# A change to a kernel

A Trainium2 kernel in raw Bass. Each change is traced through the code before it is run; then its result is given, and at the end why.

## The inputs

The reference program's inputs, by name, type and shape:

~~~text
x: float32 [2, 1024, 640]
ctx_768: float32 [2, 2048, 384]
L0_xattn_Wq: float32 [640, 640]
L0_xattn_Wk: float32 [384, 640]
L0_xattn_Wv: float32 [384, 640]
L0_xattn_Wq_ca: float32 [4, 640]
L0_xattn_Wk_ca: float32 [384, 640]
L0_xattn_Wv_ca: float32 [384, 640]
L0_xattn_Wout: float32 [640, 640]
L0_xattn_b_out: float32 [640]
~~~

## The kernel

This version passes the check below. Parts that the changes do not touch are left out, as marked.

~~~python
from contextlib import ExitStack
import concourse.bass as bass
from concourse import mybir
import numpy as np
F32 = mybir.dt.float32
F32R = mybir.dt.float32r
ALU = mybir.AluOpType
ACT = mybir.ActivationFunctionType
AX = mybir.AxisListType.X
P = 128
B, SQ, HID = 2, 1024, 640
SKV, CD, NT = 2048, 384, 4
SK = SKV - NT
NH = 8
D = HID // NH
SCALE = float(D) ** -0.5
MC, KC = HID // P, CD // P
HT = NH * NT
K3 = 3 * HT
CH = 512
HALF = HID // 2
KT = SKV // P
LASTK = SK - (KT - 1) * P
ST = SQ // P
G = B * NH
DA = D + 1
# ... lines 27 to 34 stand in the diff
PIECES = (2, 3, 2, 3, 3, 2, 3, 3, 2, 3, 3, 3)
POOL_T = (4,)
SPLIT_AT = 1
def gather_index():
    return np.linspace(0, CD - 1, SQ).astype(np.int64)
def products(a, b):
    return ((a[0], b[0]), (a[0], b[1]), (a[1], b[0]))
class Scope:
    def __init__(self, nc, stack):
        self.nc, self.stack = nc, stack
    def sb(self, name, shape, dt=F32):
        return self.stack.enter_context(self.nc.sbuf_tensor(name, shape, dt))
    def place_before(self, name, shape, dt=F32):
        with self.nc.sbuf_tensor(name, shape, dt) as t:
            return t
    def psum(self, name, shape, dt=F32):
        return self.stack.enter_context(self.nc.psum_tensor(name, shape, dt))
# ... lines 52 to 58 stand in the diff
        self.kb = [sb("kb0", [P, SKV], F32R)]
        self.qb = [sb("qb0", [P, SQ], F32R)]
        self.v_f = sb("v_f", [P, 1, KT * D])
        self.v_s = [self.split_values(s, 0)]
        self.one = sb("one", [P, 1])
        self.mpart = sb("mpart", [P, 2, ST, SKV // CH])
        self.mtop = sb("mtop", [P, 2, ST])
        self.mneg = sb("mneg", [P, 2, ST], F32R)
        self.mx_ps = None
        self.qk_in = [sem(f"at_qk_in{p}") for p in range(2)]
        self.qkb_in = [sem(f"at_qkb_in{p}") for p in range(2)]
        self.neg_in = [sem(f"at_neg_in{p}") for p in range(2)]
        self.v_in, self.vh_done, self.v_split = sem("at_v_in"), sem("at_v_hi"), sem("at_v_split")
# ... lines 72 to 78 stand in the diff
        self.o_act = sem("at_o_act")
        self.den_in = [sem(f"at_den_in{p}") for p in range(2)]
        self.rden_done = [sem(f"at_rden{p}") for p in range(2)]
        self.rden_out, self.rbc_in, self.norm_done = sem("at_rden_out"), sem("at_rbc_in"), sem("at_norm")
        self.hs_out = [sem(f"at_hs_out{p}") for p in range(2)]
    @staticmethod
    def split_values(s, p):
        return s.sb(f"v_hi{p}", [P, KT, DA], F32R), s.sb(f"v_lo{p}", [P, KT, DA], F32R)
    def second(self, s):
# ... lines 88 to 94 stand in the diff
        pool.wait_ge(self.kb_ones, p + 1)
        pool.memset(self.v_s[p][0][:, :, D:DA].bitcast(F32), 1.0).then_inc(self.v_ones, 1)
        pool.memset(self.v_s[p][1][:, :, D:DA].bitcast(F32), 0.0).then_inc(self.v_ones, 1)
    def load_a(self, sp, scratch, i, p):
        r = lambda off, n: bass.ds((2 * i + p) * D + off, n)
        f = lambda x: x.bitcast(F32)
        for dst, src in (
            (f(self.qa[p][0:D, :]), scratch["qh"][r(0, D), :]),
            (f(self.qa[p][D:P, :]), scratch["qh"][r(0, LO_A), :]),
            (f(self.ka[p][0:D, :]), scratch["kh"][r(0, D), :]),
# ... lines 105 to 134 left out
    def score_piece(self, pe, i, p, k):
# ... lines 136 to 140 left out
        if k >= 2 or not isinstance(i, int) or i or p:
            pe.wait_ge(self.mx_done, n - 1)
        pe.matmul(self.mx_ps[k % 2][:, 0:w], self.qa[p][:, qt:SQ:ST], self.ka[p][:, c * CH:c * CH + w],
                  start=True, stop=True).then_inc(self.mx_full, 1)
    def max_piece(self, dve, i, p, k):
# ... lines 146 to 149 left out
        dve.tensor_reduce(self.mpart[:, p, qt, c:c + 1], self.mx_ps[k % 2][:, 0:w], AX, ALU.max
                          ).then_inc(self.mx_done, 1)
    def top(self, dve, i, p):
        g = 2 * i + p
        dve.wait_ge(self.mx_done, (g + 1) * MXN)
# ... lines 155 to 161 left out
    def spread(self, eng, scratch, i, p):
# ... lines 163 to 171 left out
        eng.dma_start(self.rbc[:, None, :], scratch["rden"][None, bass.ds(g, 1), :].to_broadcast([D, 1, SQ])
                      ).then_inc(self.rbc_in, 16)
    def normalise(self, pool, g, p):
        pool.wait_ge(self.rbc_in, g * 16 + 32)
        pool.tensor_tensor(self.o_raw[p][0:D, :], self.o_raw[p][0:D, :], self.rbc[:], ALU.mult
                           ).then_inc(self.norm_done, 1)
        pool.wait_ge(self.norm_done, g + 2)
    def put(self, eng, scratch, g, p):
        eng.wait_ge(self.norm_done, g + 2)
        eng.dma_start(scratch["hs"][bass.ds(g * D, D), :], self.o_raw[p][0:D, :]).then_inc(self.hs_out[p], 16)
# ... lines 182 to 200 stand in the diff
        ctx_hi, ctx_lo = s.sem("pj_ctx_hi"), s.sem("pj_ctx_lo")
        x_in, x_hi, x_lo = s.sem("pj_x_in"), s.sem("pj_x_hi"), s.sem("pj_x_lo")
        full, hi_done, done = s.sem("pj_full"), s.sem("pj_hi"), s.sem("pj_done")
        ring_out = [outer.sem(f"pj_ring_out{i}") for i in range(RING)]
        v_out = [outer.sem(f"pj_v_out{i}") for i in range(2)]
        w_in = [s.sem(f"pj_w_in{n}") for n in range(4)]
        ctx0_in, x0_in = s.sem("pj_ctx0_in"), s.sem("pj_x0_in")
        w_hi, w_lo = s.sem("pj_w_hi"), s.sem("pj_w_lo")
        ca_in, ca_hi, ca_lo = s.sem("pj_ca_in"), s.sem("pj_ca_hi"), s.sem("pj_ca_lo")
        top_done = s.sem("pj_top_done")
        flat = v_t[:].rearrange("p a h t d -> p (a h t d)")
        n_k = KC * HID
# ... lines 213 to 226 left out
        NJ = len(jobs)
# ... lines 228 to 230 left out
        last = {(kind, c): n for n, (kind, c, _) in enumerate(jobs)}
        last_m = last["m", 0]
# ... lines 233 to 237 left out
        assert NR % RING == 0
        ctxT = d["ctxT"].rearrange("b (m p) s -> p b m s", p=P)
        xT = d["xT"].rearrange("b (m p) s -> p b m s", p=P)
        with nc.Block() as block:
            @block.gpsimd
            def _(pool):
                pool.sem_inc(ctx_lo, 2)
                pool.sem_inc(x_lo, 1)
                pool.sem_inc(ca_lo, 1)
                pool.memset(u_all[K3:K3 + 1, :].bitcast(F32), 1.0).then_inc(kept["u_ones"], 1)
# ... lines 248 to 260 stand in the diff
                        if c == 1:
                            pool.wait_ge(w_lo, len(stages))
                            pool.wait_ge(ca_lo, b + 1)
                            pool.dma_start(ca_f[0:K3, None, 0:NH * CD], d["caBD"].rearrange("b k n -> k b n")
                                           [:, bass.ds(b, 1), :]).then_inc(ca_in, 16)
            @block.sync
            def _(sp):
                for n, (name, stage) in enumerate(stages):
                    sp.dma_start(stage, d[name].rearrange("(m p) n -> p m n", p=P)).then_inc(w_in[n], 16)
                    if name == "wk":
                        sp.dma_start(ctx_f[0][:], ctxT[:, 0:1, :, 0:CH]).then_inc(ctx0_in, 16)
                    if name == "wqca":
                        sp.dma_start(x_f[:], xT[:, 0:1, :, 0:CH]).then_inc(x0_in, 16)
# ... lines 274 to 288 stand in the diff
                            if kind == "q":
                                to = scratch["qh"], scratch["ql"]
                            at = (bass.ds(b * HID + m * P, P), slice(c * CH, (c + 1) * CH))
                            sp.wait_ge(hi_done, b * NSP + ns + 1)
                            sp.dma_start(to[0][at], hi[:].bitcast(F32)).then_inc(ring_out[nr % RING], 16)
                            sp.wait_ge(done, b * NJ + n + 1 + 8)
                            sp.dma_start(to[1][at], lo[:].bitcast(F32)).then_inc(ring_out[nr % RING], 16)
                            nr += 1
                        if kind in "kqu":
                            ns += 1
                        if kind == "v" and m == (3, 1):
                            sp.wait_ge(done, b * NJ + n + 1 + 8)
# ... lines 301 to 308 stand in the diff
                    act.sem_inc(ring_out[i], 32)
                def split_ctx(b, c):
                    if b or c:
                        act.wait_ge(ctx_in[c % 2], (b * (NS // 2) + c // 2 + c % 2) * 16)
                    else:
                        act.wait_ge(ctx0_in, 16)
                    act.wait_ge(full, b * NJ + read_ctx(c - 2))
                    act.activation(ctx_s[c % 2][0][:], ctx_f[c % 2][:, 0], ACT.Copy).then_inc(ctx_hi, 1)
                def split_x(b, q):
# ... lines 318 to 321 left out
                    act.wait_ge(full, b * NJ + read_x(q - 1))
                    act.activation(x_s[0][:], x_f[:, 0], ACT.Copy).then_inc(x_hi, 1)
                def split_ca(b):
                    act.wait_ge(ca_in, (b + 1) * 16)
                    act.wait_ge(full, b * NJ + NJ)
                    act.activation(ca[0:K3, :], ca_f[0:K3, 0:NH * CD], ACT.Copy).then_inc(ca_hi, 1)
                for n, (name, stage) in enumerate(stages):
                    act.wait_ge(w_in[n], 16)
                    act.activation(w[name][0][:], stage, ACT.Copy).then_inc(w_hi, 1)
# ... lines 331 to 334 left out
                for b in range(B):
# ... lines 336 to 339 left out
                    for n, (kind, c, m) in enumerate(jobs):
# ... lines 341 to 348 left out
                        act.wait_ge(full, b * NJ + n + 1 + NJ)
                        if kind == "u":
                            dst = u_all[0:K3, bass.ds(b * SQ + c * CH, CH)]
                            act.activation(dst, banks[n % 8][0:K3, :], ACT.Copy).then_inc(hi_done, 1)
                        else:
                            act.wait_ge(ring_out[nr % RING], (b * (NR // RING) + nr // RING + 1) * 32)
                            act.activation(ring[nr % RING][0][:], banks[n % 8][:], ACT.Copy).then_inc(hi_done, 1)
                            nr += 1
            @block.vector
            def _(dve):
# ... lines 359 to 364 left out
                def split_x(b, q):
                    dve.wait_ge(x_hi, b * NQ + q + 1)
                    hi, lo = x_s
                    dve.tensor_tensor(lo[:], x_f[:, 0], hi[:].bitcast(F32), ALU.subtract).then_inc(x_lo, 1)
                def split_ca(b):
                    dve.wait_ge(ca_hi, b + 1)
                    rows = slice(HT, 2 * HT)
                    dve.tensor_tensor(ca[rows, :], ca_f[rows, 0:NH * CD], ca[rows, :].bitcast(F32),
                                      ALU.subtract).then_inc(ca_lo, 1)
                def negate_top(b):
                    dve.wait_ge(done, b * NJ + last_m + 1 + 8)
                    dve.tensor_reduce(top[:], part[:], AX, ALU.max).then_inc(top_done, 1)
                    dve.wait_ge(top_done, b * 2 + 1)
                    dve.tensor_scalar(kept["ntop"][:, b, :], top[:], -1.0, None, ALU.mult).then_inc(top_done, 1)
                    dve.wait_ge(top_done, b * 2 + 2)
# ... lines 380 to 388 left out
                for b in range(B):
# ... lines 390 to 393 left out
                    for n, (kind, c, m) in enumerate(jobs):
# ... lines 395 to 401 left out
                        if kind == "m":
                            hc, u = m
                            dve.wait_ge(full, b * NJ + n + 1 + NJ)
# ... lines 405 to 408 left out
                        if kind == "v":
                            t, u = m
                            dve.wait_ge(full, b * NJ + n + 1 + NJ)
                            if t == 0 and u == 0:
                                dve.wait_ge(v_out[c % 2], (b * (NS // 2) + c // 2 + 1) * 16)
                            dve.tensor_copy(v_t[:, c % 2, u * 4:(u + 1) * 4, t, :],
                                            bank[:, 0:HALF].rearrange("p (h d) -> p h d", d=D)).then_inc(done, 1)
# ... lines 416 to 427 left out
            def _(pe):
                pe.sem_inc(done, 8)
                pe.sem_inc(full, NJ)
                for b in range(B):
                    for n, (kind, c, m) in enumerate(jobs):
# ... lines 433 to 437 left out
                        if kind == "q" and m == 0:
                            pe.wait_ge(x_lo, b * NQ + c + 1 + 1)
                        pe.wait_ge(done, b * NJ + n + 1)
                        if kind == "m":
                            hc, u = m
                            if (hc, u) == (0, 0):
                                pe.wait_ge(ca_lo, b + 2)
                                pe.wait_ge(done, b * NJ + last["u", NQ - 1] + 1 + 8)
                            at = hc // KC * CD + hc % KC
                            pe.matmul(bank[:], ca[0:K3, at:at + (P - 1) * KC + 1:KC],
                                      u_all[0:K3, bass.ds(b * SQ + u * CH, CH)], start=True, stop=True
                                      ).then_inc(full, 1)
                            continue
                        nk = {"k": KC, "v": KC, "q": MC, "u": MC}[kind]
                        mm = None
                        for k in range(nk):
# ... lines 454 to 468 left out
                            for i, (a, y) in enumerate(pairs):
                                mm = pe.matmul(to, a, y, start=k == 0 and i == 0, stop=k == nk - 1 and i == 2)
                        mm.then_inc(full, 1)
        def written(eng):
            for i in range(RING):
                eng.wait_ge(ring_out[i], 32 + B * NR // RING * 32)
            for i in range(2):
                eng.wait_ge(v_out[i], 16 + B * NS // 2 * 16)
        return written
def shift_tokens(sp, kept, ca, b):
    for h in range(NH):
        row = ca[K3:K3 + 1, h * CD:(h + 1) * CD].rearrange("o (p c) -> o p c", c=KC)
        sp.dma_start(row.bitcast(F32), kept["ntop"][:, b, h * KC:(h + 1) * KC].bitcast(F32)
                     ).then_inc(kept["ntop_in"][b], 16)
def tokens(nc, kept, heads_at, written, d, scratch):
    with ExitStack() as stack:
        s = Scope(nc, stack)
# ... lines 486 to 500 stand in the diff
        r2 = s.sb("r2", [P, B, KC * NH])
        p2 = s.sb("p2", [P, B, KC, HT])
        f_ps = [s.psum(f"f_ps{i}", [P, CH]) for i in range(2)]
        s_ps = [s.psum(f"s_ps{i}", [P, 2, CH]) for i in range(2)]
# ... lines 505 to 515 stand in the diff
        ntop_in = kept["ntop_in"]
        s_full, e_done, pv_done = s.sem("tk_s_full"), s.sem("tk_exp"), s.sem("tk_pv")
        raw_done, t_full = s.sem("tk_raw"), s.sem("tk_t_full")
        step = s.sem("tk_step")
        d2_done, e2_done, p2_done = s.sem("tk_d2"), s.sem("tk_e2"), s.sem("tk_p2")
        g_full, g_done = s.sem("tk_g_full"), s.sem("tk_g_done")
        idx = gather_index()
        spans = []
        for c in range(KC):
            q = np.flatnonzero(idx // P == c)
            lo, hi = int(q[0]), int(q[-1]) + 1
            cuts = [lo, CH, hi] if lo < CH < hi else [lo, hi]
            spans += [(c, a, z) for a, z in zip(cuts, cuts[1:])]
        order = (1, 0)
        heads = [(b, h) for b in order for h in range(NH)]
        rows = lambda a: a.rearrange("(m p) n -> p m n", p=P)
        at = heads_at
        at.mx_ps = f_ps
# ... lines 534 to 539 stand in the diff
                xv = d["x_ones"].rearrange("b (t p) (h d) -> b p t h d", p=P, d=DA)
# ... lines 541 to 554 stand in the diff
                sp.dma_start(onehot, d["onehot"]).then_inc(oh_in, 16)
                sp.wait_ge(at.kb_ones, 1)
                at.load_b(sp, scratch, 0, 0)
                at.load_a(sp, scratch, 0, 1)
# ... lines 559 to 569 stand in the diff
                def raw_out(n):
                    act.wait_ge(pv_done, (n + 1) * pairs)
# ... lines 572 to 577 stand in the diff
                        act.wait_ge(s_full, k + 1)
                        if k >= 3:
                            act.wait_ge(pv_done, k - 2)
                        act.activation(p1[k % 3][:], s_ps[k % 2][:, :, 0:CD], ACT.Exp,
                                       scale=SCALE).then_inc(e_done, 1)
# ... lines 583 to 600 stand in the diff
                def chained(ins):
                    steps[0] += 1
                    ins.then_inc(step, 1)
                    dve.wait_ge(step, steps[0])
                def fold(n):
                    b, h = heads[n]
                    dve.wait_ge(t_full, n + 1)
                    chained(dve.reciprocal(rden[:, n % 2, :], t_ps[n % 2][:, :, HT]))
                    for c in range(KC):
# ... lines 610 to 615 left out
                def center(b):
                    v = s2[:, b].rearrange("p c (h t) -> p (c h) t", t=NT)
                    chained(dve.tensor_reduce(t2[:, b, :], v, AX, ALU.max))
                    dve.tensor_tensor(v, v, t2[:, b, :, None].to_broadcast([P, KC * NH, NT]),
                                      ALU.subtract).then_inc(d2_done, 1)
                def weigh(i, b):
                    v = s2[:, b].rearrange("p c (h t) -> p (c h) t", t=NT)
                    dve.wait_ge(e2_done, i + 1)
                    chained(dve.tensor_reduce(t2[:, b, :], v, AX, ALU.add))
                    chained(dve.reciprocal(r2[:, b, :], t2[:, b, :]))
                    dve.tensor_tensor(p2[:, b].rearrange("p c (h t) -> p (c h) t", t=NT), v,
                                      r2[:, b, :, None].to_broadcast([P, KC * NH, NT]), ALU.mult).then_inc(p2_done, 1)
                for i in range(2):
# ... lines 629 to 635 stand in the diff
                        t = tok[i][:, :, None, b * NT:(b + 1) * NT].to_broadcast([P, MC, NH, NT])
                        own = mask[:, :, :, None].to_broadcast([P, MC, NH, NT])
                        dve.tensor_tensor(bd[i][:, :, b], t, own, ALU.mult).then_inc(bd_done, 1)
                dve.wait_ge(wk2_full, 1)
                dve.wait_ge(wk2_in, 16)
                for b in range(B):
                    dve.tensor_copy(kept["wk2"][0:D, b, :, 0:HT],
                                    f_ps[0][0:D, :].rearrange("p (h b n) -> p b h n", h=NH, b=B)[:, b]
                                    ).then_inc(wk2_done, 1)
                for k in range(len(heads) * pairs):
                    n, j = divmod(k, pairs)
                    if n == 4 and j == 0:
                        dve.wait_ge(ca_hi, 1)
                        r = slice(HT, 2 * HT)
                        dve.tensor_tensor(ca[0][r, :], ca_f[r, :], ca[0][r, :].bitcast(F32),
                                          ALU.subtract).then_inc(ca_lo, 1)
                    for m in maxima(k):
                        at.max_piece(dve, 0, 0, m)
                        if m == MXN - 1:
# ... lines 655 to 677 stand in the diff
                                               caT[:, c, :], start=c == 0, stop=c == KC - 1)
                        mm.then_inc(tok_full, 1)
                def fold_keys():
                    pe.wait_ge(wqT_in, 16)
                    pe.wait_ge(bd_done, 2 * B)
                    for h in range(NH):
                        for m in range(MC):
                            mm = pe.matmul(f_ps[0][0:D, h * B * HT:(h + 1) * B * HT], wqT[:, m, h * D:(h + 1) * D],
# ... lines 686 to 700 stand in the diff
                    if k % (NH * pairs) == 0:
                        pe.wait_ge(ntop_in[b], 16 * NH)
                        if b == 0:
                            pe.wait_ge(ca_lo, 1)
                    if k >= 2:
                        pe.wait_ge(e_done, k - 1)
                    for t in range(2):
                        st = 2 * j + t
                        mm = pe.matmul(s_ps[k % 2][:, t, 0:CD],
                                       kept["u"][0:K3 + 1, b * SQ + st * P:b * SQ + (st + 1) * P],
                                       ca[b][0:K3 + 1, h * CD:(h + 1) * CD], start=True, stop=True)
                    mm.then_inc(s_full, 1)
                def token_scores(n):
                    b, h = heads[n]
                    if n == 0:
                        pe.wait_ge(wk2_done, B)
                    pe.wait_ge(raw_done, n + 1)
                    for c in range(KC):
                        mm = pe.matmul(t_ps[n % 2][:, c, :], raw[n % 2][:, c * P:(c + 1) * P],
                                       kept["wk2"][:, b, h, :], start=True, stop=True)
                    mm.then_inc(t_full, 1)
                pe.wait_ge(kept["u_ones"], 1)
                total = len(heads) * pairs
                scores(0)
                for k in range(total):
                    n, j = divmod(k, pairs)
                    b, h = heads[n]
                    if k + 1 < total:
                        scores(k + 1)
                    if n == 0 or (b == 0 and h == 0):
                        pe.wait_ge(xn_in[b][j], 32)
# ... lines 732 to 745 stand in the diff
                    if k == 5:
# ... lines 747 to 771 stand in the diff
        s_ps = [s.psum(f"at_s_ps{i}", [P, SQ]) for i in range(2)]
        o_ps = s.psum("at_o_ps", [DA, SQ])
        at.mx_ps = [s.psum(f"at_mx_ps{i}", [P, CH]) for i in range(2)]
        s_full, e_done, ph_done = s.sem("at_s_full"), s.sem("at_exp"), s.sem("at_ph")
# ... lines 776 to 778 left out
        wout_in, wout_hi, wout_lo = s.sem("at_wout_in"), s.sem("at_wout_hi"), s.sem("at_wout_lo")
# ... lines 780 to 797 left out
        with nc.Block() as block:
            @block.sync
            def _(sp):
# ... lines 801 to 803 left out
                def body(i, last):
# ... lines 805 to 810 left out
                    if not last:
                        at.shift(sp, i + 1, 0)
                        sp.wait_ge(s_full, (2 * i + 2) * KT)
                        at.load_a(sp, scratch, i + 1, 1)
                        at.load_b(sp, scratch, i + 1, 1)
# ... lines 816 to 822 stand in the diff
            @block.gpsimd
            def _(pool):
                def split_wout(k):
                    m, low = divmod(k, 2)
                    hi, lo = wout
                    if low:
                        pool.wait_ge(wout_hi, m + 1)
                        pool.tensor_tensor(lo[:, m, :], wout_f[:, m, :], hi[:, m, :].bitcast(F32),
                                           ALU.subtract).then_inc(wout_lo, 1)
                    else:
                        pool.wait_ge(wout_in, 16)
# ... lines 834 to 855 left out
                pool.memset(o_raw[1][0:D, :], 1.0).then_inc(o_ones, 1)
# ... lines 857 to 859 left out
                pool.wait_ge(wout_lo, MC)
            @block.scalar
            def _(act):
                def exp(i, j, before=None, between=lambda: None):
# ... lines 864 to 869 left out
                    act.activation(prob[j % PF][0:r, :], s_ps[j % 2][0:r, :], ACT.Exp, scale=SCALE
                                   ).then_inc(e_done, 1)
                    between()
                    act.wait_ge(e_done, n + 1)
                    act.wait_ge(pv_done, n + 1)
                    act.activation(ph[j % PB][0:r, :], prob[j % PF][0:r, :], ACT.Copy).then_inc(ph_done, 1)
                def take(i, p):
# ... lines 877 to 879 left out
                    act.activation(o_raw[p][:], o_ps[:], ACT.Copy).then_inc(at.o_act, 1)
# ... lines 881 to 923 left out
            def _(pe):
                def scores(i, j, between):
# ... lines 926 to 934 left out
                    for a, y, first in ((ka[p], qa[p], True), (kb[p], qb[p], False)):
                        rows = P if first else SHIFT + 1
                        for u in range(2):
                            mm = pe.matmul(s_ps[j % 2][0:r, u * CH:(u + 1) * CH], a[0:rows, t * P:t * P + r],
# ... lines 939 to 942 left out
                def values(i, j, between):
# ... lines 944 to 951 left out
                    for m, (a, y) in enumerate(((hi, ph), (lo, ph), (hi, pl))):
                        for u in range(2):
                            mm = pe.matmul(o_ps[:, u * CH:(u + 1) * CH], a[0:r, t, :],
# ... lines 955 to 981 left out
def output(nc, kept, at, wout, d, scratch, out):
    with ExitStack() as stack:
        s = Scope(nc, stack)
        bias = s.sb("o_bias", [P, HID])
        p2 = [s.sb(f"o_p2_{p}", [HT, P]) for p in range(2)]
# ... lines 987 to 996 left out
        xb, full = s.sem("o_xb"), s.sem("o_full")
# ... lines 998 to 1011 left out
        with nc.Block() as block:
            @block.sync
            def _(sp):
                def body(b, i, last):
                    for p in range(2):
# ... lines 1017 to 1023 left out
                        if isinstance(i, int) and b == 0 and p == 0:
                            sp.dma_start(bias[:], d["bias"].to_broadcast([P, HID])).then_inc(bias_in, 16)
# ... lines 1026 to 1038 left out
            def _(act):
                def split(b, i, p):
                    act.wait_ge(hs_in[p], (b * PAIRS + i + 1) * 16)
                    act.wait_ge(full, b * ST + 2 * i + p + 1)
                    act.activation(hs_s[p][0][:], hs_f[p][:], ACT.Copy).then_inc(hi, 1)
# ... lines 1044 to 1059 left out
            def _(dve):
# ... lines 1061 to 1064 left out
                def body(b, i, last):
                    for p in range(2):
# ... lines 1067 to 1071 left out
                        dve.wait_ge(full, n + 1 + C)
# ... lines 1073 to 1075 left out
                        dve.tensor_tensor(u(o_t[p][:]), ps[p][:, :, 0:HALF], u(x_t[p][:]), ALU.add).then_inc(done, 1)
# ... lines 1077 to 1081 left out
            def _(pe):
                def body(b, i, last):
                    for p in range(2):
# ... lines 1085 to 1093 left out
                        for u in range(2):
                            mm = pe.matmul(ps[p][:, u, 0:HALF], p2[p][:], kept["vw"][:, b, u * HALF:(u + 1) * HALF],
                                           start=False, stop=True)
                        mm.then_inc(full, 1)
                pe.sem_inc(full, C)
                pairs(pe, body)
def program(nc, d, out):
    dram = lambda name, shape: nc.dram_tensor(name, shape, F32, kind="Internal").ap()
    scratch = {
        "kh": dram("k_hi_d", [B * HID, SKV]), "kl": dram("k_lo_d", [B * HID, SKV]),
        "qh": dram("q_hi_d", [B * HID, SQ]), "ql": dram("q_lo_d", [B * HID, SQ]),
        "v": dram("v_d", [G, P, KT * D]), "hs": dram("heads_d", [B * HID, SQ]), "rden": dram("rden_d", [G, SQ]),
    }
    with ExitStack() as stack:
# ... lines 1108 to 1119 stand in the diff
        }
        wq_store = s.place_before("wq_store", [P, 2, MC, HID], F32R)
        wq_flat = s.sb("wq_place", [P, 2 * MC * HID])
        kept["ca1"] = s.place_before("ca1", [P, NH * CD], F32R)
        probs = s.sb("probs", [P, PF - 1, SQ])
        assert (PF - 1) * SQ == NH * CD
        kept["probs"] = [probs[:, i] for i in range(PF - 1)]
        x_flat = kept["x_f"][:].rearrange("p o m n -> p (o m n)")
        n_x, n_k, n_p = ST * NH * DA, KC * HID, 2 * CD
        n_c, n_m = KC * B * NT, MC * NH
        blocks = lambda a, m: a.rearrange("p (m n) -> p m n", m=m)
        kept["xn1"] = wq_flat[:, 0:n_x].rearrange("p (t h d) -> p t h d", t=ST, h=NH)
        kept["p1_0"] = blocks(wq_flat[:, n_x:n_x + n_p], 2)
# ... lines 1133 to 1146 stand in the diff
        output(nc, kept, at, wout, d, scratch, out.rearrange("b s n -> (b s) n"))
def layouts(x, ctx, Wq, Wk, Wv, Wq_ca, Wk_ca, Wv_ca, Wout, b_out):
    ca = ctx[:, SK:, :]
    wqca = np.zeros((NH, D, 3, NH, NT), Wq_ca.dtype)
    ca_bd = np.zeros((B, 3, NH, NT, NH, CD), ctx.dtype)
    for h in range(NH):
        for r in range(3):
            wqca[h, :, r, h, :] = Wq_ca[:, h * D:(h + 1) * D].T
            ca_bd[:, r, h, :, h, :] = ca
    mask = np.zeros((NH, D, NH), np.float32)
# ... lines 1157 to 1162 left out
    onehot = np.zeros((P, SQ), np.float32)
# ... lines 1164 to 1186 left out
~~~

## The check

Each version is built for the chip and then run in the instruction-level simulator with its race detector on. The run must end, and the outputs must be finite and agree with the reference within bounds. A version can fail by a data race, a semaphore race, a deadlock, NaN or inf, wrong values, a read of memory that it has not written, or a refusal by the build. The simulator fills memory that was never written with NaN and refuses most reads of bytes that still belong to an earlier tile.

## Change 1, to the kernel above

~~~diff
--- before.py
+++ after.py
@@ -27,8 +27,8 @@
 LO_A = P - D
 LO_B = D - LO_A
 SHIFT = D + LO_B
-VW_AT = (5, 6)
-MAX_FROM = 7
+RING = 5
+MAX_FROM = 6
 PB = 4
 PF = 4
 MXN = ST * SKV // CH
@@ -52,7 +52,7 @@
     def sem(self, name):
         return self.stack.enter_context(self.nc.semaphore(name))
 class Heads:
-    def __init__(self, s, spare):
+    def __init__(self, s, spare, spare2):
         sb, sem = s.sb, s.sem
         self.ka = [sb(f"ka{p}", [P, SKV], F32R) for p in range(2)]
         self.qa = [sb(f"qa{p}", [P, SQ], F32R) for p in range(2)]
@@ -72,7 +72,7 @@
         self.one_done, self.kb_ones, self.v_ones = sem("at_one"), sem("at_kb_ones"), sem("at_v_ones")
         self.mx_full, self.mx_done = sem("at_mx_full"), sem("at_mx_done")
         self.mtop_done, self.neg_done = sem("at_mtop"), sem("at_neg")
-        self.o_raw = [None, spare[0:DA, 0:SQ]]
+        self.o_raw = [spare2[0:DA, 0:SQ], spare[0:DA, 0:SQ]]
         self.den = [None, sb("den1", [P, ST])]
         self.rden = [None, sb("rden1", [P, ST])]
         self.rbc = spare[0:D, SQ:2 * SQ]
@@ -88,7 +88,6 @@
         self.kb.append(s.sb("kb1", [P, SKV], F32R))
         self.qb.append(s.sb("qb1", [P, SQ], F32R))
         self.v_s.append(self.split_values(s, 1))
-        self.o_raw[0] = s.sb("o_raw0", [DA, SQ])
         self.den[0], self.rden[0] = s.sb("den0", [P, ST]), s.sb("rden0", [P, ST])
     def fill_ones(self, pool, p):
         pool.memset(self.kb[p][3 * 32:SHIFT + 1, :].bitcast(F32), 1.0).then_inc(self.kb_ones, 1)
@@ -182,19 +181,17 @@
 def project(nc, outer, kept, w, d, scratch):
     NS = SKV // CH
     NQ = SQ // CH
-    RING = 3
     with ExitStack() as stack:
         s = Scope(nc, stack)
         ctx_f = [s.sb(f"ctx_f{i}", [P, 1, KC, CH]) for i in range(2)]
         ctx_s = [(s.sb(f"ctx_hi{i}", [P, KC, CH], F32R), s.sb(f"ctx_lo{i}", [P, KC, CH], F32R)) for i in range(2)]
         x_f = kept["x_f"]
-        ca_f = s.sb("pj_ca_f", [P, MC * HID])
+        ca_f = kept["ca_f"]
         ca = kept["ca1"]
         part = s.sb("pj_part", [P, NH * KC, 2])
         top = s.sb("pj_top", [P, NH * KC])
-        x_s = (s.sb("x_hi", [P, MC, CH], F32R), s.sb("x_lo", [P, MC, CH], F32R))
-        ring = [(s.sb(f"out_hi{i}", [P, CH], F32R), s.sb(f"out_lo{i}", [P, CH], F32R)) for i in range(RING)]
-        v_t = s.sb("v_t", [P, 2, NH, CH // P, D])
+        x_s = (kept["x_hi"], s.sb("x_lo", [P, MC, CH], F32R))
+        ring, v_t = w["ring"], w["v_t"]
         banks = [s.psum(f"bank{i}", [P, CH]) for i in range(8)]
         u_all = kept["u"]
         ctx_in = [s.sem(f"pj_ctx_in{i}") for i in range(2)]
@@ -248,13 +245,15 @@
                 for b in range(B):
                     for c in range(NS):
                         if b == 0 and c == 1:
-                            pool.wait_ge(ctx0_in, 16)
+                            pool.wait_ge(w_in[3], 16)
                         pool.wait_ge(ctx_lo, b * NS + c + 1)
                         if b or c:
                             pool.dma_start(ctx_f[c % 2][:], ctxT[:, b:b + 1, :, c * CH:(c + 1) * CH]
                                            ).then_inc(ctx_in[c % 2], 16)
                         if c < NQ and (b or c):
                             q = c
+                            if b == 0:
+                                pool.wait_ge(full, last["v", 0] + 1 + NJ)
                             pool.wait_ge(x_lo, b * NQ + q + 1)
                             pool.dma_start(x_f[:], xT[:, bass.ds(b, 1), :, q * CH:(q + 1) * CH]
                                            ).then_inc(x_in, 16)
@@ -274,15 +273,20 @@
                 for b in range(B):
                     nr = ns = 0
                     for n, (kind, c, m) in enumerate(jobs):
+                        if b == B - 1 and n == last_m + 2:
+                            sp.wait_ge(top_done, 2 * B)
+                            shift_tokens(sp, kept, ca, b)
                         if (b, kind, c, m) == (B - 1, "k", NQ, 0):
                             sp.wait_ge(full, b * NJ + read_x(NQ - 1))
                             sp.wait_ge(x_lo, B * NQ + 1)
                             for t in range(ST):
                                 sp.dma_start(kept["xn1"][:, t], d["x_ones"].rearrange("b (t p) (h d) -> b p t h d", p=P, d=DA)
                                              [1, :, t]).then_inc(kept["xn1_in"][t // 2], 16)
-                            for name in ("wkca", "caT", "mask"):
-                                sp.dma_start(kept[name][:], d[name].rearrange("(m p) n -> p m n", p=P)
+                            for name in ("wkca", "caT", "mask", "wvca"):
+                                sp.dma_start(kept[name], d[name].rearrange("(m p) n -> p m n", p=P)
                                              ).then_inc(kept["small_in"], 16)
+                            sp.wait_ge(ca_lo, B + 1)
+                            sp.dma_start(kept["ca_f"][0:K3, 0:NH * CD], d["caBD"][0]).then_inc(kept["ca0_in"], 16)
                         if kind in "kq":
                             hi, lo = ring[nr % RING]
                             to = scratch["kh"], scratch["kl"]
@@ -301,8 +305,6 @@
                             sp.dma_start(scratch["v"][bass.ds(b * NH, NH), :, c * 4 * D:(c + 1) * 4 * D]
                                          .rearrange("h p n -> p h n"),
                                          v_t[:, c % 2].rearrange("p h t d -> p h (t d)")).then_inc(v_out[c % 2], 16)
-                sp.wait_ge(top_done, 2 * B)
-                shift_tokens(sp, kept, ca, B - 1)
             @block.scalar
             def _(act):
                 for i in range(RING):
@@ -486,15 +488,15 @@
         wqT = s.sb("wqT", [P, MC, HID])
         wout = wqT
         wkca, caT, mask = kept["wkca"], kept["caT"], kept["mask"]
-        wvca = s.sb("wvca", [P, KC, HID])
+        wvca = kept["wvca"]
         tok = [s.sb(f"tok{i}", [P, MC, B * NT]) for i in range(2)]
         bd = [s.sb(f"bd{i}", [P, MC, B, NH, NT]) for i in range(2)]
-        ca_f = s.sb("ca_f", [P, NH * CD])
+        ca_f = kept["ca_f"][:, 0:NH * CD]
         ca = [s.sb("ca0", [P, NH * CD], F32R), kept["ca1"]]
         xn = [s.sb("xn0", [P, ST, NH, DA]), kept["xn1"]]
         onehot = ca_f[:, 0:SQ]
         p1 = [kept["p1_0"]] + [s.sb(f"p1_{i}", [P, 2, CD]) for i in (1, 2)]
-        raw = [kept["raw0"], s.sb("raw1", [DA, CD])]
+        raw = kept["raw"]
         rden = s.sb("tk_rden", [P, 2, KC])
         s2 = s.sb("s2", [P, B, KC, HT])
         t2 = s.sb("t2", [P, B, KC * NH])
@@ -505,11 +507,11 @@
         acc_t = [s.psum(f"acc_t_ps{i}", [P, CH]) for i in range(2)]
         acc_ps = [a[0:DA, 0:CD] for a in acc_t]
         t_ps = [a[:, CD:CD + KC * (HT + 2)].rearrange("p (c n) -> p c n", c=KC) for a in acc_t]
-        wvca_in, wqT_in, wout_in = s.sem("tk_wvca_in"), s.sem("tk_wqT_in"), s.sem("tk_wout_in")
+        wqT_in, wout_in = s.sem("tk_wqT_in"), s.sem("tk_wout_in")
         tok_full, tok_done, bd_done = s.sem("tk_tok_full"), s.sem("tk_tok"), s.sem("tk_bd")
         wk2_in, wk2_full, wk2_done = s.sem("tk_wk2_in"), s.sem("tk_wk2_full"), s.sem("tk_wk2")
         vw_full, vw_done = s.sem("tk_vw_full"), s.sem("tk_vw")
-        ca_in, ca_hi, ca_lo = s.sem("tk_ca_in"), s.sem("tk_ca_hi"), s.sem("tk_ca_lo")
+        ca_hi, ca_lo = s.sem("tk_ca_hi"), s.sem("tk_ca_lo")
         pairs = ST // 2
         xn_in = [[s.sem(f"tk_xn_in{j}") for j in range(pairs)], kept["xn1_in"]]
         oh_in = s.sem("tk_onehot_in")
@@ -534,6 +536,8 @@
         def maxima(k):
             k -= MAX_FROM * pairs
             return [k] if 0 <= k < MXN else []
+        def folded(n):
+            return 4 * (n + 1) + (n >= NH) + 2 * (n > NH)
         with nc.Block() as block:
             @block.sync
             def _(sp):
@@ -541,14 +545,12 @@
                 def values(b):
                     for t in range(ST):
                         sp.dma_start(xn[b][:, t], xv[b, :, t]).then_inc(xn_in[b][t // 2], 16)
-                sp.dma_start(wvca[:], rows(d["wvca"])).then_inc(wvca_in, 16)
+                written(sp)
                 sp.dma_start(kept["wk2"][:], d["wk2_frame"]).then_inc(wk2_in, 16)
                 sp.dma_start(wqT[:], rows(d["wqT"])).then_inc(wqT_in, 16)
-                sp.dma_start(ca_f[0:K3, :], d["caBD"][0]).then_inc(ca_in, 16)
                 shift_tokens(sp, kept, ca[0], 0)
                 sp.wait_ge(wk2_full, 1)
                 sp.dma_start(wout[:], rows(d["wout"])).then_inc(wout_in, 16)
-                written(sp)
                 at.load_a(sp, scratch, 0, 0)
                 values(0)
                 sp.wait_ge(ca_lo, 1)
@@ -559,11 +561,11 @@
                 at.shift(sp, 0, 0)
             @block.gpsimd
             def _(pool):
+                written(pool)
                 at.fill_ones(pool, 0)
                 pool.memset(at.one[:], 1.0).then_inc(at.one_done, 1)
                 pool.wait_ge(at.v_ones, 2)
                 pool.wait_ge(at.one_done, 1)
-                written(pool)
                 at.split_v(pool, scratch, 0, 0)
             @block.scalar
             def _(act):
@@ -572,6 +574,20 @@
                     if n >= 2:
                         act.wait_ge(t_full, n - 1)
                     act.activation(raw[n % 2][:], acc_ps[n % 2], ACT.Copy).then_inc(raw_done, 1)
+                def exp2(i):
+                    b = order[i]
+                    act.wait_ge(d2_done, i + 1)
+                    act.activation(s2[:, b], s2[:, b], ACT.Exp, scale=SCALE).then_inc(e2_done, 1)
+                def vw_out(k):
+                    b, u = divmod(k, 2)
+                    act.wait_ge(vw_full, k + 1)
+                    act.activation(kept["vw"][:, b, u * HALF:(u + 1) * HALF], f_ps[u][0:HT, 0:HALF],
+                                   ACT.Copy).then_inc(vw_done, 1)
+                def copy_gathered(i):
+                    b = order[i]
+                    act.wait_ge(g_full, i + 1)
+                    act.activation(kept["p2g"][:, b, :], s_ps[b][0:HT].rearrange("p u n -> p (u n)"),
+                                   ACT.Copy).then_inc(g_done, 1)
                 for n, (b, h) in enumerate(heads):
                     for j in range(pairs):
                         k = n * pairs + j
@@ -583,18 +599,19 @@
                         if j == 1 and n:
                             raw_out(n - 1)
                     if n == 3:
-                        act.wait_ge(ca_in, 16)
+                        act.wait_ge(kept["ca0_in"], 16)
                         act.activation(ca[0][0:K3, :], ca_f[0:K3, :], ACT.Copy).then_inc(ca_hi, 1)
-                    if n in VW_AT:
-                        i = VW_AT.index(n)
-                        act.wait_ge(vw_full, i + 1)
-                        for u in range(2):
-                            act.activation(kept["vw"][:, i, u * HALF:(u + 1) * HALF], f_ps[u][0:HT, 0:HALF],
-                                           ACT.Copy).then_inc(vw_done, 1)
+                    if n == NH:
+                        exp2(0)
                 raw_out(len(heads) - 1)
-                for i, b in enumerate(order):
-                    act.wait_ge(d2_done, i + 1)
-                    act.activation(s2[:, b], s2[:, b], ACT.Exp, scale=SCALE).then_inc(e2_done, 1)
+                vw_out(0)
+                copy_gathered(0)
+                vw_out(1)
+                exp2(1)
+                vw_out(2)
+                vw_out(3)
+                copy_gathered(1)
+                act.wait_ge(g_done, B)
             @block.vector
             def _(dve):
                 steps = [0]
@@ -629,7 +646,7 @@
                     dve.wait_ge(tok_full, i + 1)
                     dve.tensor_copy(tok[i][:], f_ps[i][:, 0:MC * B * NT].rearrange("p (m t) -> p m t", m=MC)
                                     ).then_inc(tok_done, 1)
-                dve.wait_ge(kept["small_in"], 48)
+                dve.wait_ge(kept["small_in"], 64)
                 dve.wait_ge(tok_done, 2)
                 for i in range(2):
                     for b in range(B):
@@ -655,23 +672,18 @@
                             at.top(dve, 0, 0)
                     if n and j == 1:
                         fold(n - 1)
+                        if n == NH:
+                            center(order[0])
+                        if n == NH + 1:
+                            weigh(0, order[0])
                 fold(len(heads) - 1)
-                for b in order:
-                    center(b)
-                for i, b in enumerate(order):
-                    weigh(i, b)
-                for i, b in enumerate(order):
-                    dve.wait_ge(g_full, i + 1)
-                    dve.tensor_copy(kept["p2g"][:, b, :], s_ps[b][0:HT].rearrange("p u n -> p (u n)")
-                                    ).then_inc(g_done, 1)
-                dve.wait_ge(g_done, B)
+                center(order[1])
+                weigh(1, order[1])
             @block.tensor
             def _(pe):
                 def fold_tokens():
-                    pe.wait_ge(kept["small_in"], 48)
+                    pe.wait_ge(kept["small_in"], 64)
                     for i, wt in enumerate((wkca, wvca)):
-                        if i:
-                            pe.wait_ge(wvca_in, 16)
                         for m in range(MC):
                             for c in range(KC):
                                 mm = pe.matmul(f_ps[i][:, m * B * NT:(m + 1) * B * NT], wt[:, c, m * P:(m + 1) * P],
@@ -686,15 +698,22 @@
                                            bd[0][:, m].rearrange("p b h t -> p (b h t)"),
                                            start=m == 0, stop=m == MC - 1)
                     mm.then_inc(wk2_full, 1)
-                def fold_values(b):
+                def fold_values(b, u):
                     pe.wait_ge(wout_in, 16)
                     if b:
-                        pe.wait_ge(vw_done, 2 * b)
-                    for u in range(2):
-                        for m in range(MC):
-                            mm = pe.matmul(f_ps[u][0:HT, 0:HALF], bd[1][:, m, b].rearrange("p h t -> p (h t)"),
-                                           wout[:, m, u * HALF:(u + 1) * HALF], start=m == 0, stop=m == MC - 1)
+                        pe.wait_ge(vw_done, u + 1)
+                    for m in range(MC):
+                        mm = pe.matmul(f_ps[u][0:HT, 0:HALF], bd[1][:, m, b].rearrange("p h t -> p (h t)"),
+                                       wout[:, m, u * HALF:(u + 1) * HALF], start=m == 0, stop=m == MC - 1)
                     mm.then_inc(vw_full, 1)
+                def gather(i):
+                    b = order[i]
+                    pe.wait_ge(p2_done, i + 1)
+                    pe.wait_ge(e_done, total - 1 + (b == (total - 1) % 2))
+                    for c, a, z in spans:
+                        mm = pe.matmul(s_ps[b][0:HT, a // CH, a % CH:a % CH + z - a], p2[:, b, c, :],
+                                       onehot[:, a:z], start=True, stop=True)
+                    mm.then_inc(g_full, 1)
                 def scores(k):
                     n, j = divmod(k, pairs)
                     b, h = heads[n]
@@ -732,14 +751,14 @@
                     pe.wait_ge(e_done, k + 1)
                     if j == 0 and n >= 2:
                         pe.wait_ge(raw_done, n - 1)
-                        pe.wait_ge(step, 4 * (n - 1))
+                        pe.wait_ge(step, folded(n - 2))
                     for t in range(2):
                         mm = pe.matmul(acc_ps[n % 2], xn[b][:, 2 * j + t, h, :], p1[k % 3][:, t, :],
                                        start=j == 0 and t == 0, stop=j == pairs - 1 and t == 1)
                     mm.then_inc(pv_done, 1)
                     for m in maxima(k):
                         if m == 0:
-                            pe.wait_ge(vw_done, 2 * B)
+                            pe.wait_ge(wk2_done, B)
                         at.score_piece(pe, 0, 0, m)
                     if k == 3:
                         fold_tokens()
@@ -747,25 +766,21 @@
                         fold_keys()
                     if j == 1 and n:
                         token_scores(n - 1)
-                    if j == 0 and n in VW_AT:
-                        i = VW_AT.index(n)
-                        if i == 0:
-                            pe.wait_ge(wk2_done, B)
-                        fold_values(i)
+                pe.wait_ge(oh_in, 16)
+                pe.wait_ge(at.mx_done, MXN)
+                fold_values(0, 0)
                 token_scores(len(heads) - 1)
-                pe.wait_ge(oh_in, 16)
-                for i, b in enumerate(order):
-                    pe.wait_ge(p2_done, i + 1)
-                    for c, a, z in spans:
-                        mm = pe.matmul(s_ps[b][0:HT, a // CH, a % CH:a % CH + z - a], p2[:, b, c, :],
-                                       onehot[:, a:z], start=True, stop=True)
-                    mm.then_inc(g_full, 1)
+                gather(0)
+                fold_values(0, 1)
+                fold_values(1, 0)
+                fold_values(1, 1)
+                gather(1)
 def attend(nc, kept, at, wout, d, scratch):
     with ExitStack() as stack:
         s = Scope(nc, stack)
         at.second(s)
         ka, kb, qa, qb, v_s, o_raw = at.ka, at.kb, at.qa, at.qb, at.v_s, at.o_raw
-        wout_f = s.sb("wout_f", [P, MC, HID])
+        wout_f = kept["ca_f"][:].rearrange("p (m n) -> p m n", m=MC)
         prob = kept["probs"] + [s.sb("prob_last", [P, SQ])]
         ph = [s.sb(f"prob_hi{i}", [P, SQ], F32R) for i in range(PB)]
         pl = [s.sb(f"prob_lo{i}", [P, SQ], F32R) for i in range(PB)]
@@ -816,7 +831,7 @@
                         finish(i, 1)
                 sp.wait_ge(at.kb_ones, 2)
                 at.load_b(sp, scratch, 0, 1)
-                sp.dma_start(wout_f[:], d["wout"].rearrange("(m p) n -> p m n", p=P)).then_inc(wout_in, 16)
+                sp.dma_start(wout_f, d["wout"].rearrange("(m p) n -> p m n", p=P)).then_inc(wout_in, 16)
                 both(sp, body)
                 sp.wait_ge(at.hs_out[0], 16 + 16 * G // 2)
                 sp.wait_ge(at.hs_out[1], 16 + 16 * (G // 2 - 1))
@@ -1108,12 +1123,11 @@
         s = Scope(nc, stack)
         kept = {
             "u": s.sb("u", [3 * HT + 1, B * SQ], F32R),
-            "wk2": s.sb("wk2", [DA, B, NH, HT + 2]),
-            "vw": s.sb("vw", [HT, B, HID]),
-            "p2g": s.sb("p2g", [HT, B, SQ]),
             "u_ones": s.sem("u_ones"),
             "x_f": s.sb("x_f", [P, 1, MC, CH]),
+            "ca_f": s.sb("ca_f", [P, MC * HID]),
             "small_in": s.sem("small_in"),
+            "ca0_in": s.sem("ca0_in"),
             "xn1_in": [s.sem(f"xn1_in{j}") for j in range(ST // 2)],
             "ntop_in": [s.sem(f"ntop_in{b}") for b in range(B)],
             "ntop": s.sb("ntop", [P, B, NH * KC], F32R),
@@ -1133,14 +1147,26 @@
         kept["wkca"] = blocks(x_flat[:, 0:n_k], KC)
         kept["caT"] = blocks(x_flat[:, n_k:n_k + n_c], KC)
         kept["mask"] = blocks(x_flat[:, n_k + n_c:n_k + n_c + n_m], MC)
-        kept["raw0"] = x_flat[0:DA, n_k + n_c + n_m:n_k + n_c + n_m + CD]
+        kept["x_hi"] = s.place_before("x_hi", [P, MC, CH], F32R)
+        x_hi_flat = s.sb("x_hi_place", [P, MC * CH])
+        kept["wvca"] = blocks(x_hi_flat[:, 0:n_k], KC)
+        raw1 = x_hi_flat[0:DA, n_k:n_k + CD]
+        raw0 = x_flat[0:DA, n_k + n_c + n_m:n_k + n_c + n_m + CD]
+        kept["raw"] = [raw0, raw1]
         with ExitStack() as inner:
             ws = Scope(nc, inner)
             pair = lambda n, k, c: (ws.sb(f"{n}_hi", [P, k, c], F32R), ws.sb(f"{n}_lo", [P, k, c], F32R))
-            w = {"wq": (wq_store[:, 0], wq_store[:, 1]), "wk": pair("wk", KC, HID), "wv": pair("wv", KC, HID),
+            ring = [(ws.sb(f"out_hi{i}", [P, CH], F32R), ws.sb(f"out_lo{i}", [P, CH], F32R)) for i in range(RING)]
+            v_t = ws.sb("v_t", [P, 2, NH, CH // P, D])
+            w = {"ring": ring, "v_t": v_t, "wq": (wq_store[:, 0], wq_store[:, 1]), "wk": pair("wk", KC, HID), "wv": pair("wv", KC, HID),
                  "wqca": pair("wqca", MC, K3)}
             written = project(nc, s, kept, w, d, scratch)
-        at = Heads(s, x_flat)
+        kept |= {
+            "wk2": s.sb("wk2", [DA, B, NH, HT + 2]),
+            "vw": s.sb("vw", [HT, B, HID]),
+            "p2g": s.sb("p2g", [HT, B, SQ]),
+        }
+        at = Heads(s, x_flat, x_hi_flat)
         tokens(nc, kept, at, written, d, scratch)
         wout = w["wq"]
         attend(nc, kept, at, wout, d, scratch)
~~~

### Trace

1. Hunks in order.
 - Constants: `RING = 5` becomes global, `MAX_FROM` goes 7 to 6, `VW_AT` goes.
 - Heads: `o_raw[0]` becomes `spare2[0:DA, 0:SQ]`; its own tile goes.
 - project tiles: `ca_f` and `x_hi` come from `kept`, `ring` and `v_t` from `w`.
 - Pool: the wait at b=0, c=1 is on `w_in[3]`, and one on `full` precedes the x load.
 - Project sync: `shift_tokens` for the last batch moves into the job loop; `wvca` and `caBD[0]` are loaded early.
 - tokens tiles: `wvca`, `ca_f` and `raw` come from `kept`; `written` comes first on sync and Pool.
 - tokens tail: `exp2`, `vw_out`, `copy_gathered` on ScalarE; `center`/`weigh` split; `fold_values(b, u)` and `gather` after the loop; `folded(n)`.
 - attend: `wout_f` is `kept["ca_f"]`.
 - program: `x_hi_place`; `wk2`, `vw`, `p2g` are allocated after the inner scope.

2. Ring arithmetic. k gives 4*5 and q gives 2*5 outputs a batch, so NR=30 and 30 % 5 = 0. A slot is used 6 times a batch at +32. ScalarE waits `(b * 6 + nr // 5 + 1) * 32`, first 32, met by `act.sem_inc(ring_out[i], 32)`; the final wait is 32 + 384. These agree.

3. Does memory released by the inner scope get overwritten while output DMAs still read it? Ring is 5*2*2048 = 20480 bytes and `v_t` 20480, so the first 40960 bytes of that scope. Then come `wk2` 2176, `vw` 5120, `p2g` 8192, `ka` 16384, `qa` 8192 (to 40064) and `kb0` across the edge. `wk2`, `ka` and `qa` loads follow `written(sp)`. `fill_ones` writes `kb0` after `written(pool)`, now first on Pool. `vw` and `p2g` are written by ScalarE only after PE results; for `vw` the chain is `written(sp)`, `wout_in`, `vw_full`, and for `p2g` PE has waited `oh_in`, also issued after `written(sp)`. Each new owner is thus behind the drain.

4. Space, project: u 8192, x_f 10240, ca_f 12800, ntop 192, wq_place 25600, probs 12288, x_hi_place 10240 = 79552. Inner: 40960 + 15360 + 15360 + 3840 = 75520. Own: ctx_f 12288, ctx_s 24576, part and top 288, x_lo 10240 = 47392. Sum 202464, against about 212992.
 Attend: 79552 + 15488 = 95040; Heads 52804; second 22720; prob_last 4096, ph 16384, pl 16384: 207428. It fits, with about 5,400 spare. Tokens: 147844 plus about 56.8 KB, near 204.6 KB, fits too.

5. Early `wvca` into `x_hi`. The DMA follows `sp.wait_ge(full, b * NJ + read_x(NQ - 1))` and `x_lo, B * NQ + 1`. The same `read_x` guards ScalarE's overwrite of `x_s[0]`, so PE's readers are covered; VectorE's read is covered by `x_lo`. `wvca` takes columns 0..1919, `raw1` 1920..2303, inside 2560. `small_in` gets four DMAs, 64, and both waiters ask for 64. `o_raw[0]` (columns 0..1023) is written in attend, after `wvca` is spent.

6. Early `caBD[0]` into `ca_f`. `ca_lo` starts at 1 by Pool and gains one per split, so `B + 1` = 3 means both splits have read it. `ca0_in` reaches 16, ScalarE waits 16 at n=3. `onehot` overwrites after tokens' `ca_lo` 1. Could sync's wait stall the ring for ever? `split_ca(1)` needs the `ca_in` DMA, issued by Pool right after the x chunk that sync's older `x_lo` wait already needs. Where ScalarE calls the split is left out; no cycle shows.

7. `shift_tokens` at `n == last_m + 2` needs that index within the job list, and `negate_top(1)` not held behind later ring output. The job list and that call are left out. Likewise Pool's `full, last["v", 0] + 1 + NJ` needs chunk 0's v jobs before any q job of chunk 1; the ctx DMA of chunk 1 is issued above it. The printed lines give no cycle. `w_in[3]` is raised by a sync loop without a visible wait, so it only delays.

8. `folded`. `fold` chains 1+3 steps. After fold(7): 32, then center makes 33. fold(8): 37, weigh makes 39. fold(9): 43. The function gives folded(7)=32, folded(8)=36+1=37, folded(9)=40+1+2=43, folded(13)=59. All match the reads of `t_ps` that must end before `acc_ps[n % 2]` restarts.

9. `exp2(0)` sits after n=8 on ScalarE. center(1) runs at VectorE n=8, j=1, after fold(7), which needs `token_scores(7)` at PE k=33 and `raw_out(7)` at ScalarE k=33: all earlier. `weigh(0, ...)` at n=9 waits `e2_done` 1, raised after k=35's exp. PE up to k=35 needs `mx_done` at most 10, given before. No cycle. Batch 1's `s2` is complete, since order is (1, 0); later folds touch `s2[:, 0]`.

10. Maxima run k=24..55, below 64. The first piece waits `wk2_done` 2, so `f_ps[0]` is free; `f_ps[1]`'s reader ended before `bd_done`. `fold_values(0, 0)` waits `mx_done` 32, so both f banks are free.

11. Tail order. PE: fv(0,0), token_scores(15), gather(0), fv(0,1), fv(1,0), fv(1,1), gather(1). ScalarE: raw_out(15), vw_out 0, copy 0, vw_out 1, exp2(1), vw_out 2, 3, copy 1. `fv(1,0)` waits `vw_done` 1, `fv(1,1)` waits 2, which vw_out(1) raises before exp2(1). exp2(1) needs center(0) after token_scores(15), already issued. gather(1) needs weigh(1), after exp2(1). It ends.
 PSUM: gather(0) writes `s_ps[1]` after `e_done` 64 (k=63 was there), gather(1) writes `s_ps[0]` after 63. vw_out reads one f bank while PE fills the other. No bank conflict.

12. Is the final `vw` write closed, with no wait on `vw_done` 4? ScalarE ends at `act.wait_ge(g_done, B)`, and copy_gathered(1) follows vw_out(3) there. The Trainium skill's TensorE page calls ScalarE a strict FIFO queue, though issue order alone is not completion. The reader is in `output`, behind the attend block as well. Block-end behaviour is not printed; no concrete race follows.

13. Operand legality: ScalarE copies PSUM to SBUF fp32 for `p2g` and `vw`, which the PSUM page allows. `wout_f` is 5*640 = 3200 columns, exactly `ca_f`; its DMA comes in the attend block after `onehot`'s last read, which gather(1)'s `g_full` and `g_done` close.

14. Weighing: no printed line yields a fault. Riskiest is the reuse of ring memory, closed by `written` first on both queues; the residual risk is a deadlock from the unseen job order in step 7. The forecast is a pass.

Verdict before the run: it passes the check (chance of passing: 79 in 100).

### Result

The version passed the check.

## Why change 1 passed

A near version read memory that it had not written, or went out of bounds:

~~~text
RuntimeError: Attempt to read data for sbuf tensor v_t (id: 41) accessed memory that's potentially conflicting with
  - p1_1 (line 45, 
~~~

From that version to this one (the hunks that bear on the fault; 4 others are left out):

~~~diff
--- before.py
+++ after.py
@@ -192,6 +192,5 @@
         top = s.sb("pj_top", [P, NH * KC])
         x_s = (kept["x_hi"], s.sb("x_lo", [P, MC, CH], F32R))
-        ring = [(s.sb(f"out_hi{i}", [P, CH], F32R), s.sb(f"out_lo{i}", [P, CH], F32R)) for i in range(RING)]
-        v_t = s.sb("v_t", [P, 2, NH, CH // P, D])
+        ring, v_t = w["ring"], w["v_t"]
         banks = [s.psum(f"bank{i}", [P, CH]) for i in range(8)]
         u_all = kept["u"]
@@ -545,4 +546,5 @@
                     for t in range(ST):
                         sp.dma_start(xn[b][:, t], xv[b, :, t]).then_inc(xn_in[b][t // 2], 16)
+                written(sp)
                 sp.dma_start(kept["wk2"][:], d["wk2_frame"]).then_inc(wk2_in, 16)
                 sp.dma_start(wqT[:], rows(d["wqT"])).then_inc(wqT_in, 16)
@@ -550,5 +552,4 @@
                 sp.wait_ge(wk2_full, 1)
                 sp.dma_start(wout[:], rows(d["wout"])).then_inc(wout_in, 16)
-                written(sp)
                 at.load_a(sp, scratch, 0, 0)
                 values(0)
@@ -561,9 +562,9 @@
             @block.gpsimd
             def _(pool):
+                written(pool)
                 at.fill_ones(pool, 0)
                 pool.memset(at.one[:], 1.0).then_inc(at.one_done, 1)
                 pool.wait_ge(at.v_ones, 2)
                 pool.wait_ge(at.one_done, 1)
-                written(pool)
                 at.split_v(pool, scratch, 0, 0)
             @block.scalar
@@ -1156,5 +1157,7 @@
             ws = Scope(nc, inner)
             pair = lambda n, k, c: (ws.sb(f"{n}_hi", [P, k, c], F32R), ws.sb(f"{n}_lo", [P, k, c], F32R))
-            w = {"wq": (wq_store[:, 0], wq_store[:, 1]), "wk": pair("wk", KC, HID), "wv": pair("wv", KC, HID),
+            ring = [(ws.sb(f"out_hi{i}", [P, CH], F32R), ws.sb(f"out_lo{i}", [P, CH], F32R)) for i in range(RING)]
+            v_t = ws.sb("v_t", [P, 2, NH, CH // P, D])
+            w = {"ring": ring, "v_t": v_t, "wq": (wq_store[:, 0], wq_store[:, 1]), "wk": pair("wk", KC, HID), "wv": pair("wv", KC, HID),
                  "wqca": pair("wqca", MC, K3)}
             written = project(nc, s, kept, w, d, scratch)
~~~

The easiest place to break is memory that `project` gives back while its last output DMAs still read it. The near version shows this: the simulator stopped a read of `v_t` because its bytes conflicted with `p1_1`. There `v_t` was the last tile of `project`'s own stack. By the printed sizes it lay at bytes 181984 to 202464, and `p1_1` in `tokens` at about 196600 to 199600. The accesses are likely the `v_out` DMA and ScalarE's exponential into `p1[k % 3]`, which waits on `s_full` and not on `written`.

This version puts `ring` and `v_t` first in the inner scope, 40960 bytes from 79552 to 120512. The next owners are `wk2`, `vw`, `p2g`, `ka`, `qa` and the first 896 bytes of `kb0`. `written(sp)` now stands before the `wk2` load, and `written(pool)` before `at.fill_ones(pool, 0)`. `vw` and `p2g` are written only after PE's waits on `wout_in` and `oh_in`, whose DMAs follow `written(sp)`.

The message shows that the simulator can stop a read of a tile whose bytes a later tile has written. The Trainium skill's DMA page says that only the full semaphore increment of a DMA means that all its data has landed, and `written` waits for the full counts.

On a chip. No chip run of this version is shown, and a pass in the simulator leaves that open.

The trace in hindsight. The forecast was right. Step 3 decided it: it placed `ring` and `v_t` in the first 40960 bytes, named each new owner and tied each first write to `written`. It did not remark that `p1_1`, written without that wait, now lies beyond those bytes. Recounted: 202464 bytes in `project`, 207428 in `attend`, and step totals 32, 37, 43 and 59 all hold. Step 7 rested on the left-out job list and the unseen call of `negate_top`; part of step 6 rested on the unseen call of `split_ca`. The pass settles both doubts about a deadlock, and step 12's doubt about the last `vw` write, for the simulator only.

To carry over. When a tile that an output DMA still reads is moved within a stack of scopes, compute which later tiles take its bytes and check that each one's first writer comes after the wait on that DMA's completion, whichever engine writes it.
